# A change to a kernel

A Trainium2 kernel in raw Bass. Each change is traced through the code before it is run; then its result is given, and at the end why.

## The inputs

The reference program's inputs, by name, type and shape:

~~~text
x: float32 [8, 256, 1024]
ctx_4096: float32 [8, 256, 1024]
pos_BxS2: int32 [8, 256]
mask_BxSxS2_ik0: int32 [8, 256, 256]
L0_xattn_Wq: float32 [1024, 4096]
L0_xattn_Wk: float32 [1024, 1024]
L0_xattn_Wv: float32 [1024, 1024]
L0_xattn_Wo: float32 [4096, 1024]
L0_ffn_qweight: int32 [128, 1024]
L0_ffn_qzeros: int32 [8, 128]
L0_ffn_scales: float32 [8, 1024]
L0_ffn_bias: float32 [1024]
~~~

## The kernel

This version passes the check below. Parts that the changes do not touch are left out, as marked.

~~~python
from contextlib import ExitStack
import numpy as np
import concourse.bass as bass
from concourse import mybir
ALU = mybir.AluOpType
ACT = mybir.ActivationFunctionType
F32 = mybir.dt.float32
F32R = mybir.dt.float32r
I32 = mybir.dt.int32
U8 = mybir.dt.uint8
AX = mybir.AxisListType
P = 128
E = 1024
KT = E // P
B, S = 8, 256
H, KVH, D = 32, 8, 128
HD2 = D // 2
HALVES = 2
HB = B // HALVES
HT = HB * S
TT = HT // P
CT = 512
NW = 512
# ... lines 24 to 31 left out
BITS = 4
NIB = 32 // BITS
GS = 128
L_M1, L_M7, L_M5, L_M2, L_M6, A11, A22 = range(7)
M1, M7, M4, M5, M3, M2, M6 = range(7)
BK_S, BK_Q, BK_T, BK_O = (0, 4), 2, 4, 6
# ... lines 38 to 43 stand in the diff
    steps = np.arange(0, D, 2, dtype=np.float32) / np.float32(D)
    inv_freq = np.float32(1) / np.power(THETA, steps.astype(np.float64)).astype(np.float32)
    freqs = np.arange(MAX_POS, dtype=np.float32)[:, None] * inv_freq[None]
# ... lines 47 to 49 left out
def build(nc, x, ctx_t, x_tiles, x_pieces, pos, mask, wq, wk, wv, wo, qweight, qzeros, scales, bias, table, ident, out):
    x_rows = x.rearrange("b s e -> (b s) e").rearrange("(r p) e -> r p e", p=P)
    o_rows = out.rearrange("b s e -> (b s) e").rearrange("(r p) e -> r p e", p=P)
    mask_rows = mask.rearrange("(h b) (q p) k -> h p b q k", p=P, b=HB)
    with ExitStack() as stack:
        def sem(name):
            return stack.enter_context(nc.semaphore(name))
        def dram(name, shape):
            return nc.dram_tensor(name, shape, F32, kind="Internal").ap()
        def sb(name, shape, dt):
            return stack.enter_context(nc.sbuf_tensor(name, shape, dt))
        identity = sb("identity", [P, P], F32)
        xring = [sb(f"xring{i}", [P, E], F32) for i in range(2)]
        wraw = [sb(f"wraw{i}", [P, E], F32) for i in range(2)]
        idx = sb("idx", [P, 2 * TT], I32)
        idx_neg = sb("idx_neg", [P, 2 * TT], I32)
        stats = sb("stats", [P, 2 * TT, 2, 6], F32)
        mean_var = sb("mean_var", [P, 2 * TT, 2], F32)
        ln_tmp = sb("ln_tmp", [P, 4, 2 * TT], F32)
        inv_std = sb("inv_std", [P, 2 * TT], F32)
# ... lines 70 to 72 left out
        ps = stack.enter_context(nc.psum_tensor("ps", [P, 8, NW], F32))
        with ExitStack() as early:
            def sb_ab(name, shape, dt):
                return early.enter_context(nc.sbuf_tensor(name, shape, dt))
# ... lines 77 to 81 left out
            scores = sb_ab("scores", [P, HB * 2 * NW], F32)
            probs = sb_ab("probs", [P, 2, 2, 2, S], F32)
            rope_tmp = sb_ab("rope_tmp", [P, 2, NW], F32)
# ... lines 85 to 88 left out
            ahead = [sb_ab(f"ahead{i}", [P, E], F32) for i in range(2)]
        with ExitStack() as late:
            def sb_c(name, shape, dt):
# ... lines 92 to 103 stand in the diff
        xc_dram = dram("xc_scratch", [8, P, 2, CT])
# ... lines 105 to 110 stand in the diff
        probs_t = [q_t[:, 4096 + i * 2048:6144 + i * 2048].rearrange("p (l a k n) -> p l a k n", l=2, a=4, k=2)
                   for i in range(2)]
# ... lines 113 to 115 left out
        score_v = scores[:, 0:2 * E].rearrange("p (r j n) -> p r j n", r=2, j=2)
        squares = [scores[:, i * E:(i + 1) * E] for i in range(2)]
        mask_add = scores[:, 2 * E:4 * E].rearrange("p (b n) -> p b n", b=HB)
        cring = [scores[:, i * E:(i + 1) * E].rearrange("p (k c) -> p k c", k=KT) for i in range(2)]
        cring_wv = [scores[:, i * E:(i + 1) * E].rearrange("p (a c) -> p a c", a=2) for i in range(2)]
# ... lines 121 to 124 left out
        x_tile = [b.rearrange("p (k t) -> p k t", k=KT) for b in xbuf]
        next_raw = [b[:, :].rearrange("p (k t) -> p k t", k=2) for b in (*xring, *ahead)]
# ... lines 127 to 129 left out
        rope_half = [rope_tmp, s_buf[:, 0:2 * NW].rearrange("p (a n) -> p a n", a=2)]
        moments = [probs[:, :, :, :, :].rearrange("p a b c k -> p (a b c k)").rearrange("p (i t) -> p i t", i=2),
                   scores[:, 2 * E:4 * E].rearrange("p (i t) -> p i t", i=2)]
        moment_rows = o_buf[0:2 * TT, 0, 0, :, :].rearrange("t a k -> t (a k)").rearrange("t (i p) -> t i p", p=P)[:, 0:2, :]
        rope_q = o_buf[:, :, :, :, :].rearrange("p a b c k -> p a (b c k)").rearrange("p c (w t) -> p c w t", w=2)
# ... lines 135 to 144 stand in the diff
        x_in = [sem(f"x_in{i}") for i in range(4)]
        raw_in = [sem(f"raw_in{i}") for i in range(2)]
# ... lines 147 to 150 left out
        right_in = [sem(f"right_in{i}") for i in range(2)]
# ... lines 152 to 154 left out
        dense_in, bias_in = sem("dense_in"), sem("bias_in")
# ... lines 156 to 160 left out
        out_stored = sem("out_stored")
# ... lines 162 to 167 left out
        ln_chain, ln_var, ln_root, ln_ready = sem("ln_chain"), sem("ln_var"), sem("ln_root"), sem("ln_ready")
# ... lines 169 to 177 left out
        av_done, o_copied, comb_done = sem("av_done"), sem("o_copied"), sem("comb_done")
        left_hi, left_lo = sem("left_hi"), sem("left_lo")
# ... lines 180 to 189 stand in the diff
                lh, ll = left(k)
                rh, rl = right(k)
                eng.matmul(dst, lh, rh, start=(k == first), stop=False)
                eng.matmul(dst, lh, rl, start=False, stop=False)
                mm = eng.matmul(dst, ll, rh, start=False, stop=(k == last))
            return mm
        def hold(eng):
            eng.sem_inc(held, 1)
# ... lines 198 to 203 left out
        def row_tile(r):
            tset, half, bb, qt = r // 8, r // 4 % 2, r // 2 % 2, r % 2
            return (half * HB + bb * 2 + tset) * 2 + qt
        M_LEFT = (L_M1, L_M7, A22, L_M5, A11, L_M2, L_M6)
        RIGHT_SUMS = {M1: ALU.add, M7: ALU.add, M4: ALU.subtract, M3: ALU.subtract, M6: ALU.add}
        EVEN, ODD = 0, 8
        M_TO = {M1: ((ODD, 1, ALU.add),),
                M7: ((EVEN, 0, ALU.add),),
                M4: ((EVEN, 0, ALU.add), (ODD, 0, ALU.add)),
                M5: ((EVEN, 0, ALU.subtract), (EVEN, 1, ALU.add)),
                M3: ((EVEN, 1, ALU.add), (ODD, 1, ALU.add)),
                M2: ((ODD, 0, ALU.add), (ODD, 1, ALU.subtract)),
                M6: ((ODD, 1, ALU.add),)}
        def spared(m):
            return len(M_TO[m]) == 2, sum(len(M_TO[i]) == 2 for i in range(m))
        def rights_in(s):
            n = s // 2 + 1
            return (n + min(n, PAIRS // 2)) * 16
        def sums_before(s):
# ... lines 223 to 229 stand in the diff
            def load_ring(item):
                if item >= 2:
# ... lines 232 to 234 left out
                elif item >= C_WV0:
# ... lines 236 to 239 left out
            def load_head(i, src):
                if i >= 2:
                    sp.wait_ge(w_lo, i - 1)
                sp.dma_start(w_raw[i % 2], src).then_inc(raw_in[i % 2], 16)
            def load_rows(t):
                if t >= 2:
                    sp.wait_ge(ln_chain, 2 * t - 2)
                sp.dma_start(xring[t % 2][:, :], x_rows[t]).then_inc(x_in[t % 2], 16)
            def load_piece(i):
                if i < 2:
                    sp.wait_ge(ln_chain, 4 * TT)
# ... lines 251 to 378 left out
            def attention(G, half, first=False, last=False, switch=False):
                g, nh = (0, 1) if switch else (G - half * 8 + 1, half)
                for u8 in range(UPG):
# ... lines 382 to 391 left out
                    if 0 <= j < 2 and not last:
                        src = wq[(2 * (p + 2) + j) % H] if switch else wq[G * 4 + (2 * par + 4 + j - 32 * half)]
# ... lines 394 to 439 left out
            def load_right(s):
# ... lines 441 to 452 left out
                elif m == M4:
                    sp.dma_start(blocks, wo[p, :, :, 0:NW].rearrange("j d c -> d j c")).then_inc(right_in[s % 2], 16)
                elif m == M3:
                    sp.dma_start(blocks, wo[p, :, :, NW:E].rearrange("j d c -> d j c")).then_inc(right_in[s % 2], 16)
                elif m == M5:
                    sp.dma_start(raw[:, 0:NW], wo[p, 1, :, NW:E]).then_inc(right_in[s % 2], 16)
                else:
                    sp.dma_start(raw[:, 0:NW], wo[p, 0, :, 0:NW]).then_inc(right_in[s % 2], 16)
# ... lines 461 to 467 left out
            for s in range(4, STEPS):
# ... lines 469 to 475 left out
                if s < 20:
                    r = (s - 4 + 8) % 16
                    sp.dma_start(rows[:, r, :], x_rows[row_tile(r)]).then_inc(rows_in[r // 8], 16)
                if s == 20:
                    sp.dma_start(packed, qweight).then_inc(dense_in, 16)
                if s == 21:
# ... lines 482 to 503 stand in the diff
            def kv_bank(k):
                if k >= 4:
# ... lines 506 to 509 left out
                return ps[:, BK_KV[k % 4], :]
            def value_unit(k, items=None, first=False):
                t = k % TT
                bank = kv_bank(k)
                for i in range(KT):
# ... lines 515 to 518 left out
                    mm = products(pe, bank, lambda i: [act_v[:, l, i, t * P:(t + 1) * P] for l in range(2)],
                                  lambda i: [wv_parts[:, i, l, :] for l in range(2)], [i], 0, KT - 1)
                mm.then_inc(kv_done, 1)
            def key_unit(k, head):
# ... lines 523 to 525 left out
                products(pe, kv_bank(k), lambda i: [wq_t[:, head % 2, i, l, :] for l in range(2)],
                         lambda i: [act_v[:, l, i, c * CT:(c + 1) * CT] for l in range(2)],
                         range(KT), 0, KT - 1).then_inc(kv_done, 1)
            def table_fill(f):
# ... lines 530 to 534 left out
                for i in range(4):
                    mm = pe.transpose(ps[:, BK_T + f % 2, i * P:(i + 1) * P],
# ... lines 537 to 560 left out
            def query(pair, i, part, m, pieces=None):
# ... lines 562 to 566 left out
                for k0 in (4 * part, 4 * part + 2):
                    if pieces is not None:
                        pe.wait_ge(next_lo, pieces + k0 // 2 + 1)
                    mm = products(pe, ps[:, BK_Q + j, :], lambda k: [wq_t[:, j, k, l, :] for l in range(2)],
# ... lines 571 to 574 left out
            def score(G, u8, first=False, fresh=False):
# ... lines 576 to 585 left out
                for j in range(2):
                    for qt in range(2):
                        q0 = b % 2 * S + qt * P
                        mm = products(pe, ps[:, BK_S[u8 % 2] + j, qt * S:(qt + 1) * S],
# ... lines 590 to 606 left out
            def turn(u8):
# ... lines 608 to 613 left out
                for kt in range(2):
                    bank = ps[:, tail_bank(u8) + kt, :].rearrange("p (a n i) -> p n a i", a=4, n=4)
                    for j in range(2):
                        for qt in range(2):
                            mm = pe.transpose(bank[:, 2 * j + qt], probs[:, par, j, qt, kt * P:(kt + 1) * P], identity[:, :])
# ... lines 619 to 661 left out
            def block_step(m, p, s, slot):
                pe.wait_ge(left_lo, s + 1)
                pe.wait_ge(right_lo, s + 1)
                ends = isinstance(p, int) and p == PAIRS - 1
                begins = isinstance(p, int) and p == 0
                onto = m == M7
                for i in range(8):
                    if begins:
                        if m > 0:
                            pe.wait_ge(m_out, 8 * (m - 1) + i + 1)
# ... lines 672 to 677 left out
                    lh, ll = [a_parts[:, slot, l, i * P:(i + 1) * P] for l in range(2)]
                    rh, rl = [b_parts[:, slot, l, :] for l in range(2)]
                    dst = ps[:, i, :]
                    pe.matmul(dst, lh, rh, start=(begins and not onto), stop=False, skip_group_check=True)
                    pe.matmul(dst, lh, rl, start=False, stop=False, skip_group_check=True)
                    mm = pe.matmul(dst, ll, rh, start=False, stop=ends, skip_group_check=True)
                    if i == 7:
                        mm.then_inc(step_done, 1)
                    elif ends:
                        mm.then_inc(m_done, 1)
            for m in range(7):
                block_step(m, 0, m * PAIRS, 0)
                with pe.Fori(0, 7) as h:
# ... lines 691 to 726 stand in the diff
                act.wait_ge(c_in[item % 2], (item // 2 + 1) * 16)
                if C_WV1 <= item < C_H1 or item >= C_WV0:
                    a = item - (C_WV1 if item < C_H1 else C_WV0)
                    act.wait_ge(kv_done, V_H0_N0 + TT if item < C_H1 else V_H1_N1 + TT)
                    act.activation(wv_parts[:, 2 * a:2 * a + 2, 0, :], cring_wv[item % 2], ACT.Copy).then_inc(c_hi, 1)
# ... lines 732 to 735 left out
                act.activation(act_v[:, 0, :, t * P:(t + 1) * P], cring[item % 2], ACT.Copy).then_inc(c_hi, 1)
            def head_hi(i, count, freed=None):
# ... lines 738 to 740 left out
                act.activation(wq_t[:, i % 2, :, 0, :], w_raw[i % 2], ACT.Copy).then_inc(w_hi, 1)
            def value_hi(k):
# ... lines 743 to 745 left out
                act.activation(kv_out[k % 4][:, 0, :], ps[:, BK_KV[k % 4], :], ACT.Copy).then_inc(kv_hi, 1)
            def store_unit(k):
                act.wait_ge(kv_lo, k + 1)
                src = kv_out[k % 4].bitcast(F32)
                if is_value(k):
                    t = k % TT
                    n = 1 if V_H0_N1 <= k < K_H1 else 0
                    b, kt = (HB if k >= V_H1_N1 else 0) + t // 2, t % 2
                    dst = v_dram[b, :, kt, :, n * NW:(n + 1) * NW]
                else:
                    half, u = (0, k - K_H0) if k < V_H0_N1 else (1, k - K_H1)
                    dst = k_dram[u // 2, half * 2 + u % 2]
# ... lines 758 to 854 left out
            def tail_high(u8):
                act.wait_ge(tail_turned, u8 - 3)
                act.wait_ge(av_done, TAIL + (u8 - 5))
                for kt in range(2):
                    bank = (BK_Q if u8 < 7 else BK_S[1]) + kt
# ... lines 860 to 922 left out
                attention(G)
            attention(7, switch=True)
# ... lines 925 to 940 stand in the diff
                    else:
                        act.wait_ge(step_done, (m + 1) * PAIRS)
                    act.activation(spare[:, i, :], ps[:, i, :], ACT.Copy).then_inc(m_spared, 1)
            for s in range(2, STEPS):
                step_hi(s)
                if s % PAIRS == 0:
# ... lines 947 to 971 stand in the diff
            def ring_lo(item):
                dve.wait_ge(c_hi, item + 1)
                if C_WV1 <= item < C_H1 or item >= C_WV0:
                    a = item - (C_WV1 if item < C_H1 else C_WV0)
                    dst, hi, src = (wv_parts[:, 2 * a:2 * a + 2, 1, :], wv_parts[:, 2 * a:2 * a + 2, 0, :],
                                    cring_wv[item % 2])
                else:
                    t = item % TT if item < TT else item - C_H1
                    dst, hi, src = (act_v[:, 1, :, t * P:(t + 1) * P], act_v[:, 0, :, t * P:(t + 1) * P],
                                    cring[item % 2])
                dve.tensor_tensor(dst, src, hi.bitcast(F32), ALU.subtract).then_inc(c_lo, 1)
            def head_lo(i):
                dve.wait_ge(w_hi, i + 1)
                dve.tensor_tensor(wq_t[:, i % 2, :, 1, :], w_raw[i % 2], wq_t[:, i % 2, :, 0, :].bitcast(F32),
                                  ALU.subtract).then_inc(w_lo, 1)
            def value_lo(k):
                dve.wait_ge(kv_hi, k + 1)
                dve.tensor_tensor(kv_out[k % 4][:, 1, :], ps[:, BK_KV[k % 4], :], kv_out[k % 4][:, 0, :].bitcast(F32),
                                  ALU.subtract).then_inc(kv_lo, 1)
            def rotate(tmp, bank, c, done):
                dve.tensor_tensor(tmp[:, 0, :], ps[:, bank, :], rope[:, c, 0, :], ALU.mult)
                dve.tensor_tensor(tmp[0:HD2, 1, :], ps[HD2:D, bank, :], rope[HD2:D, c, 1, :], ALU.mult)
                dve.tensor_tensor(tmp[HD2:D, 1, :], ps[0:HD2, bank, :], rope[0:HD2, c, 1, :],
                                  ALU.mult).then_inc(done, 1)
# ... lines 996 to 1138 left out
            def step_lo(s):
                dve.wait_ge(left_hi, s + 1)
                dve.tensor_tensor(a_parts[:, s % 2, 1, :], xring[s % 2][:, :], a_parts[:, s % 2, 0, :].bitcast(F32),
                                   ALU.subtract).then_inc(left_lo, 1)
# ... lines 1143 to 1160 left out
            def tail_low(u8):
                for kt in range(2):
                    dve.wait_ge(tail_hi, 2 * (u8 - 4) + kt + 1)
                    bank = (BK_Q if u8 < 7 else BK_S[1]) + kt
                    hi, lo = [probs_t[u8 % 2][:, l, :, kt, :] for l in range(2)]
# ... lines 1166 to 1234 left out
            def product_out(m):
                two, before = spared(m)
                for i in range(8):
                    if two:
                        dve.wait_ge(m_spared, 8 * before + i + 1)
                    elif i < 7:
                        dve.wait_ge(m_done, 7 * m + i + 1)
                    else:
                        dve.wait_ge(step_done, (m + 1) * PAIRS)
                    base, n, op = M_TO[m][0]
                    dst = rows[:, base + i, n * NW:(n + 1) * NW]
                    if op == ALU.add:
                        dve.tensor_tensor(dst, ps[:, i, :], dst, ALU.add).then_inc(m_out, 1)
                    else:
                        dve.tensor_tensor(dst, dst, ps[:, i, :], ALU.subtract).then_inc(m_out, 1)
            def product_again(m, i):
                base, n, op = M_TO[m][1]
# ... lines 1252 to 1277 stand in the diff
                    if m == M1:
                        dve.wait_ge(rows_in[1], 8 * 16)
                    if m == M7:
                        dve.wait_ge(rows_in[0], 8 * 16)
                    product_out(m)
                step_lo(s)
                if s > PAIRS and 2 <= s % PAIRS < 6:
                    if spared(s // PAIRS - 1)[0]:
                        for i in range(2):
                            product_again(s // PAIRS - 1, 2 * (s % PAIRS - 2) + i)
# ... lines 1288 to 1333 stand in the diff
                for t in range(TT):
                    i = half * TT + t
                    pool.indirect_dma_start(gathered[:, t, :], None, table,
                                            bass.IndirectOffsetOnAxis(ap=idx[:, i:i + 1], axis=0)).then_inc(table_in, 16)
            def rope_sum(tmp, wait, value, done):
                pool.wait_ge(wait, value)
                pool.tensor_tensor(tmp[:, 0, :], tmp[:, 0, :], tmp[:, 1, :], ALU.add).then_inc(done, 1)
# ... lines 1341 to 1352 left out
            def centre_piece(i):
# ... lines 1354 to 1356 left out
                pool.tensor_tensor(x_pair[i % 4], x_pair[i % 4], mean, ALU.subtract).then_inc(x_centred, 1)
            def centre_tile(t):
                pool.wait_ge(x_in[t % 4], (10 if t % 4 < 2 else 2) * 16 + (t // 4 + 1) * 16)
                mean = moments[0][:, 0, t * P:(t + 1) * P].rearrange("p (a t) -> p a t", a=1).broadcast_to([P, KT, P])
                pool.tensor_tensor(x_tile[t % 4], x_tile[t % 4], mean, ALU.subtract).then_inc(x_centred, 1)
# ... lines 1362 to 1382 left out
            def turned_lo(G, u8):
                pool.wait_ge(pt_hi, G * UPG + (u8 + 1))
                hi, lo = [probs_t[u8 % 2][:, l, :, :, :].rearrange("p a k n -> p (a k n)") for l in range(2)]
# ... lines 1386 to 1398 left out
            def step_lo(s):
                pool.wait_ge(right_hi, s + 1)
                pool.tensor_tensor(b_parts[:, s % 2, 1, :], wraw[s % 2][:, 0:NW], b_parts[:, s % 2, 0, :].bitcast(F32),
                                  ALU.subtract).then_inc(right_lo, 1)
            def right_summed(s):
# ... lines 1404 to 1407 left out
                one, two = wraw[s % 2][:, 0:NW], wraw[s % 2][:, NW:E]
                if m == M4:
                    one, two = two, one
                pool.tensor_tensor(wraw[s % 2][:, 0:NW], one, two, RIGHT_SUMS[m]).then_inc(right_sum, 1)
            def attention(G, first=False, last=False):
                for u8 in range(UPG):
# ... lines 1414 to 1427 left out
                    if last and u8 in (5, 6):
                        step_lo(u8 - 5)
# ... lines 1430 to 1434 left out
                attention(G)
            attention(7)
# ... lines 1437 to 1442 stand in the diff
                if s + 1 < STEPS:
                    right_summed(s + 1)
# ... lines 1445 to 1454 stand in the diff
    x = np.asarray(inputs["x"])
    tiles = x.reshape(HALVES * TT, P, KT, P)[:TT].transpose(0, 3, 2, 1)
    pieces = x.reshape(HALVES, 2, CT, KT // 2, 2, P)[1].transpose(0, 2, 4, 3, 1).reshape(KT, P, 2, CT)
    laid = {**inputs, "x_tiles": tiles, "x_pieces": pieces}
    a = {name: np.asarray(laid[name]) for name in _INS}
    a["ctx_4096"] = a["ctx_4096"].reshape(HALVES * TT, P, KT, P).transpose(0, 3, 2, 1)
    a["pos_BxS2"] = a["pos_BxS2"].reshape(HALVES * TT, P).T
    a["L0_xattn_Wq"] = a["L0_xattn_Wq"].reshape(KT, P, H, D).transpose(2, 1, 0, 3)
    a["L0_xattn_Wk"] = a["L0_xattn_Wk"].reshape(KT, P, KVH, D).transpose(2, 1, 0, 3)
# ... lines 1464 to 1479 left out
~~~

## The check

Each version is built for the chip and then run in the instruction-level simulator with its race detector on. The run must end, and the outputs must be finite and agree with the reference within bounds. A version can fail by a data race, a semaphore race, a deadlock, NaN or inf, wrong values, a read of memory that it has not written, or a refusal by the build. The simulator fills memory that was never written with NaN and refuses most reads of bytes that still belong to an earlier tile. The race detector takes semaphore waits and drains, with what follows from them, as order. Queue order serves between TensorE's matmuls and transposes, except in the row-tile case below; on another engine it does not order a compute instruction's write after an earlier compute instruction's read, whatever the distance. It also counts as data races, when nothing orders them, two engines on one PSUM bank and 32-partition quadrant, reads included; two matmuls from different row tiles of one tiling mode into one bank and quadrant; and two Pool instructions in which different Q7 cores both read or both write the same 16 partitions, the cores being counted from each operand's start partition. A wait on an engine's compute instruction covers its earlier compute instructions. Most reads of SBUF or PSUM bytes last written under another tensor's name are refused, padding included.

## Change 1, to the kernel above

~~~diff
--- before.py
+++ after.py
@@ -38,6 +38,9 @@
 BK_KV = (6, 7, 0, 1)
 UNITS_A = 64
 V_H0_N0, K_H0, V_H0_N1, V_H1_N1, K_H1, V_H1_N0 = 0, 8, 24, 32, 40, 56
+D_M1, D_M2, D_M6, D_M7, D_M4, D_M5, D_M3 = range(7)
+D_RIGHT = (4, 5, 1, 2, 3, 0, 6)
+KS = KT // 2
 TILES = ((0, 0), (1, 0), (0, 1), (1, 1))
 C_H0, C_WV1, C_H1, C_WV0 = 0, 8, 12, 20
 def rope_table():
@@ -92,12 +95,14 @@
                 return late.enter_context(nc.sbuf_tensor(name, shape, dt))
             a_parts = sb_c("a_parts", [P, 2, 2, E], F32R)
             b_parts = sb_c("b_parts", [P, 2, 2, NW], F32R)
-            dense = sb_c("dense", [P, 4, E], F32)
+            left_c = sb_c("left_c", [P, KS, E], F32)
             rows = sb_c("rows", [P, 16, E], F32)
-            w_parts = sb_c("w_parts", [P, KT, 2, E], F32R)
-            zero_words = sb_c("zero_words", [P, E // NIB], I32)
+            turned = sb_c("turned", [P, 8 * E], F32)
+            left_b = sb_c("left_b", [P, KS, E], F32)
+            left_m = sb_c("left_m", [P, 2, E], F32)
             bias_rows = sb_c("bias_rows", [P, E], F32)
             spare = sb_c("spare", [P, 8, NW], F32)
+            xn = sb_c("xn", [P, 4, E], F32)
         k_dram = dram("k_scratch", [KVH, B // 2, P, 2, CT])
         v_dram = dram("v_scratch", [B, P, 2, 2, KVH * D])
         mean_dram = dram("mean_scratch", [2, HALVES * HT])
@@ -105,6 +110,8 @@
         rope_dram = dram("rope_scratch", [HALVES, 2, P, 2, CT])
         left_dram = dram("left_scratch", [7, HALVES * PAIRS, P, 2, S])
         sq_dram = dram("sq_scratch", [4, P, 4, S])
+        y_dram = dram("y_scratch", [2, KT, P, E])
+        w_dram = dram("w_scratch", [KS, P, 7, NW])
         act_v = act_t[:, :].rearrange("p (l k t) -> p l k t", l=2, k=KT)
         wv_parts = q_t[:, :].rearrange("p (k l c) -> p k l c", k=KT, l=2)
         q_parts = q_t[:, 0:4096].rearrange("p (c j l t) -> p c j l t", c=2, j=2, l=2)
@@ -135,10 +142,14 @@
         s_sums = s_buf[:, :].rearrange("p (o t) -> p o t", o=5)
         w_raw = [b[:, :].rearrange("p (k d) -> p k d", k=KT) for b in wraw]
         mask_i = o_buf[:, :, :, :, :].bitcast(I32).rearrange("p a b c k -> p a b c k")
-        packed, scale_rows = dense[:, 0, :].bitcast(I32), dense[:, 1, :]
-        zeros_f, w_full = dense[:, 2, :].bitcast(I32), dense[:, 3, :]
-        xn = [dense[:, i, :] for i in range(4)]
-        x2t = [a_parts[:, i, :, :].rearrange("p l (k t) -> p l k t", k=KT) for i in range(2)]
+        packed, scale_rows = turned[:, 0:E].bitcast(I32), turned[:, E:2 * E]
+        zeros_f = turned[:, 2 * E:3 * E].bitcast(I32)
+        w_pair = turned[:, 3 * E:5 * E].rearrange("p (h c) -> p h c", h=2)
+        w_sums = turned[:, 5 * E:7 * E].rearrange("p (o c) -> p o c", o=4)
+        zero_words = turned[:, 7 * E:7 * E + E // NIB].bitcast(I32)
+        turned_v = turned[:, :].rearrange("p (b k r i) -> p r k b i", b=4, k=KT, r=8)
+        turned_s = turned[:, :].rearrange("p (b k n) -> p k b n", b=4, k=KT)
+        main = [left_m[:, 0, :], left_m[:, 1, :], xring[0][:, :], xring[1][:, :]]
         ident_in, pos_in, mask_in = sem("ident_in"), sem("pos_in"), sem("mask_in")
         c_in = [sem(f"c_in{i}") for i in range(2)]
         wv_in = [sem(f"wv_in{i}") for i in range(4)]
@@ -180,10 +191,15 @@
         right_sum, right_hi, right_lo = sem("right_sum"), sem("right_hi"), sem("right_lo")
         step_done, m_done, m_out = sem("step_done"), sem("m_done"), sem("m_out")
         m_spared, m_added = sem("m_spared"), sem("m_added")
-        z_step, dq_step, wf_full, wf_hi, wf_lo = sem("z_step"), sem("dq_step"), sem("wf_full"), sem("wf_hi"), sem("wf_lo")
-        y_norm, y_done, y_hi, y_lo = sem("y_norm"), sem("y_done"), sem("y_hi"), sem("y_lo")
+        c_ld, b_ld, m_ld = [[sem(f"{n}_ld{k}") for k in range(KS)] for n in "cbm"]
+        w_made, w_summed, w_stored = sem("w_made"), sem("w_summed"), sem("w_stored")
+        y_norm, y_pool, y_turned, even_stored = sem("y_norm"), sem("y_pool"), sem("y_turned"), sem("even_stored")
+        odd_stored = [sem(f"odd_stored{k}") for k in range(KS)]
+        s1_made, left_summed, c_less = sem("s1_made"), sem("left_summed"), sem("c_less")
+        d_copied, d_out, u_added, biased, biased_v = (sem("d_copied"), sem("d_out"), sem("u_added"), sem("biased"),
+                                                      sem("biased_v"))
+        z_step, dq_step = sem("z_step"), sem("dq_step")
         held = sem("held")
-        ffn_done, ffn_added, biased = sem("ffn_done"), sem("ffn_added"), sem("biased")
         block = stack.enter_context(nc.Block())
         def products(eng, dst, left, right, ks, first, last):
             for k in ks:
@@ -223,7 +239,25 @@
             m, p = s // PAIRS, s % PAIRS
             return sum(PAIRS for i in range(m) if i in RIGHT_SUMS) + (p if m in RIGHT_SUMS else 0)
         STEPS = 7 * PAIRS
-        DENSE_AT = (25, 28, 34, 37, 40, 43, 54, 57)
+        DENSE_AT = (25, 27, 35, 37, 43, 45, 54, 56)
+        SUMS_AT = (28, 38, 46, 57)
+        EVEN_AT = (91, 92, 93, 94, 95, 102, 103, 104)
+        BIAS_AT = (93, 94, 95, 96, 101, 104, 107, 110)
+        END = STEPS + 7 * KS
+        def dense_part(s):
+            return (s - STEPS) // KS, (s - STEPS) % KS
+        def dense_left(d, k):
+            if d == D_M1:
+                return left_c[:, k, :]
+            return left_b[:, k, :] if d == D_M5 else main[k]
+        def bank_ready(eng, d, i):
+            if i < 7:
+                eng.wait_ge(m_done, 7 * (7 + d) + i + 1)
+            else:
+                eng.wait_ge(step_done, STEPS + (d + 1) * KS)
+        def store_turned(eng, tset, kt, a, done):
+            eng.dma_start(y_dram[tset, kt].rearrange("(b i) (a n) -> a i b n", b=4, a=4)[a],
+                          turned_s[32 * a:32 * a + 32, kt]).then_inc(done, 16)
         @block.sync
         def _(sp):
             sp.dma_start(identity[:, :], ident).then_inc(ident_in, 16)
@@ -482,22 +516,76 @@
                     sp.dma_start(scale_rows, scales.rearrange("r (a n) -> r a n", a=1).broadcast_to([KT, P // KT, E])
                                  ).then_inc(dense_in, 16)
                 if s == 22:
-                    sp.dma_start(zero_words[:, :],
+                    sp.dma_start(zero_words,
                                  qzeros.rearrange("g (a w) -> g a w", a=1).broadcast_to([KT, P // KT, E // NIB])
                                  ).then_inc(dense_in, 16)
                 if s == 23:
                     sp.dma_start(bias_rows[:, :], bias.rearrange("(a n) -> a n", a=1).broadcast_to([P, E])
                                  ).then_inc(bias_in, 16)
-            for r in range(16):
-                if r < 15:
-                    sp.wait_ge(ffn_added, 2 * r + 2)
-                    sp.dma_start(o_rows[row_tile(r)], rows[:, r, :]).then_inc(out_stored, 16)
-                else:
-                    for n in range(2):
-                        sp.wait_ge(ffn_added, 2 * r + n + 1)
-                        sp.dma_start(o_rows[row_tile(r)][:, n * NW:(n + 1) * NW], rows[:, r, n * NW:(n + 1) * NW]
-                                     ).then_inc(out_stored, 16)
-            sp.wait_ge(out_stored, 17 * 16)
+                if s - 5 in SUMS_AT:
+                    k = SUMS_AT.index(s - 5)
+                    sp.wait_ge(w_summed, 4 * k + 4)
+                    sp.dma_start(w_dram[k, :, 0:4, :], w_sums).then_inc(w_stored, 16)
+                    sp.dma_start(w_dram[k, :, 4, :], w_pair[:, 0, 0:NW]).then_inc(w_stored, 16)
+                    sp.dma_start(w_dram[k, :, 5:7, :], w_pair[:, 1, :].rearrange("p (o c) -> p o c", o=2)
+                                 ).then_inc(w_stored, 16)
+                if 107 <= s < 111:
+                    sp.wait_ge(y_turned, 8)
+                    for kt in (2 * (s - 107), 2 * (s - 107) + 1):
+                        for a in range(4):
+                            store_turned(sp, 0, kt, a, even_stored)
+            def dense_right(s):
+                d, k = dense_part(s)
+                sp.wait_ge(right_lo, s - 1)
+                sp.dma_start(wraw[s % 2][:, 0:NW], w_dram[k, :, D_RIGHT[d], :]).then_inc(right_in[s % 2], 16)
+            def dense_main(s, tset, kt, free):
+                sp.wait_ge(left_lo, free)
+                sp.dma_start(main[s % KS], y_dram[tset, kt]).then_inc(m_ld[s % KS], 16)
+            def store_half(r, n):
+                sp.dma_start(o_rows[row_tile(r)][:, n * NW:(n + 1) * NW], rows[:, r, n * NW:(n + 1) * NW]
+                             ).then_inc(out_stored, 16)
+            sp.wait_ge(even_stored, 32 * 16)
+            sp.wait_ge(w_stored, 12 * 16)
+            for s in range(STEPS, END):
+                d, k = dense_part(s)
+                if d == D_M1:
+                    sp.dma_start(left_c[:, k, :], y_dram[0, k]).then_inc(c_ld[k], 16)
+                elif d == D_M2:
+                    dense_main(s, 0, KS + k, s - 3)
+                elif d == D_M6:
+                    if k == 0:
+                        dense_right(s)
+                        sp.wait_ge(y_turned, 16)
+                        for j in range(2):
+                            for kt in (j, KS + j):
+                                for a in range(4):
+                                    store_turned(sp, 1, kt, a, odd_stored[j])
+                    sp.wait_ge(odd_stored[k], 8 * 16)
+                    dense_main(s, 1, k, s - 3)
+                    sp.dma_start(left_b[:, k, :], y_dram[1, KS + k]).then_inc(b_ld[k], 16)
+                elif d == D_M7:
+                    dense_main(s, 1, k, s - 3)
+                elif d == D_M4:
+                    dense_main(s, 1, KS + k, s - 3)
+                elif d == D_M3:
+                    dense_main(s, 0, KS + k, s - 7)
+                if s != STEPS + D_M6 * KS:
+                    dense_right(s)
+                if d == D_M4:
+                    for i in (2 * k, 2 * k + 1):
+                        sp.wait_ge(d_out, i + 1)
+                        store_half(i, 0)
+                if d == D_M3:
+                    for i in (2 * k, 2 * k + 1):
+                        sp.wait_ge(d_out, 24 + i + 1)
+                        store_half(8 + i, 0)
+            for i in range(8):
+                sp.wait_ge(d_out, 32 + i + 1)
+                store_half(8 + i, 1)
+            for i in range(8):
+                sp.wait_ge(d_out, 40 + i + 1)
+                store_half(i, 1)
+            sp.wait_ge(out_stored, 32 * 16)
         @block.tensor
         def _(pe):
             pe.wait_ge(ident_in, 16)
@@ -691,36 +779,31 @@
                     block_step(m, None, h * 2 + (m * PAIRS + 1), 1)
                     block_step(m, None, h * 2 + (m * PAIRS + 2), 0)
                 block_step(m, PAIRS - 1, m * PAIRS + PAIRS - 1, 1)
-            def y_fill(f):
-                r = f // 2
-                pe.wait_ge(y_norm, r + 1)
-                if f < 2:
-                    pe.wait_ge(m_out, 48 + f + 1)
-                else:
-                    pe.wait_ge(y_lo, f - 1)
-                for i in range(4):
-                    k = 4 * (f % 2) + i
-                    mm = pe.transpose(ps[:, f % 2, i * P:(i + 1) * P], xn[r % 4][:, k * P:(k + 1) * P], identity[:, :])
-                mm.then_inc(y_done, 1)
-            def dense(r):
-                pe.wait_ge(y_lo, 2 * r + 2)
-                for n in range(2):
-                    bank = 2 + 2 * (r % 2) + n
-                    if r < 2:
-                        pe.wait_ge(m_out, 48 + bank + 1)
-                    else:
-                        pe.wait_ge(ffn_added, 2 * (r - 2) + n + 1)
-                    products(pe, ps[:, bank, :], lambda k: [x2t[r % 2][:, l, k, :] for l in range(2)],
-                             lambda k: [w_parts[:, k, l, n * NW:(n + 1) * NW] for l in range(2)],
-                             range(KT), 0, KT - 1).then_inc(ffn_done, 1)
-            pe.wait_ge(wf_lo, KT)
-            for f in range(4):
-                y_fill(f)
-            for r in range(16):
-                dense(r)
-                if r + 2 < 16:
-                    y_fill(2 * (r + 2))
-                    y_fill(2 * (r + 2) + 1)
+            def dense_step(s):
+                d, k = dense_part(s)
+                pe.wait_ge(left_lo, s + 1)
+                pe.wait_ge(right_lo, s + 1)
+                onto = d in (D_M2, D_M4, D_M3)
+                for i in range(8):
+                    if k == 0:
+                        if d == D_M1:
+                            pe.wait_ge(m_out, 48 + i + 1)
+                        elif d == D_M2:
+                            pe.wait_ge(d_copied, i + 1)
+                        else:
+                            pe.wait_ge(d_out, 8 * (d - 2) + i + 1)
+                    lh, ll = [a_parts[:, s % 2, l, i * P:(i + 1) * P] for l in range(2)]
+                    rh, rl = [b_parts[:, s % 2, l, :] for l in range(2)]
+                    dst = ps[:, i, :]
+                    pe.matmul(dst, lh, rh, start=(k == 0 and not onto), stop=False, skip_group_check=True)
+                    pe.matmul(dst, lh, rl, start=False, stop=False, skip_group_check=True)
+                    mm = pe.matmul(dst, ll, rh, start=False, stop=(k == KS - 1), skip_group_check=True)
+                    if i == 7:
+                        mm.then_inc(step_done, 1)
+                    elif k == KS - 1:
+                        mm.then_inc(m_done, 1)
+            for s in range(STEPS, END):
+                dense_step(s)
         @block.scalar
         def _(act):
             def ring_hi(item):
@@ -925,16 +1008,13 @@
             with act.Fori(8, 15) as G:
                 attention(G)
             attention(15, last=True)
-            def dense_hi(i):
-                if i == 0:
+            def product_copied(m, n):
+                if n > 0:
+                    act.wait_ge(m_added, 8 * n)
+                else:
                     for s in range(2):
                         act.wait_ge(o_stored[s], 32 * 32)
                     act.wait_ge(sums_stored, 64 * 16)
-                act.wait_ge(wf_full, i + 1)
-                act.activation(w_parts[:, i, 0, :], w_full, ACT.Copy).then_inc(wf_hi, 1)
-            def product_copied(m, n):
-                if n > 0:
-                    act.wait_ge(m_added, 8 * n)
                 for i in range(8):
                     if i < 7:
                         act.wait_ge(m_done, 7 * m + i + 1)
@@ -947,25 +1027,40 @@
                     two, n = spared(s // PAIRS - 1)
                     if two:
                         product_copied(s // PAIRS - 1, n)
-                if s - 1 in DENSE_AT:
-                    dense_hi(DENSE_AT.index(s - 1))
-                if s == 92:
+                if s == 90:
                     act.wait_ge(ln_var, 2)
                     act.activation(ln_tmp[:, 1, 0:8], ln_tmp[:, 0, 0:8], ACT.Sqrt).then_inc(ln_root, 1)
-            def dense_fill_hi(f):
-                r, k = f // 2, 4 * (f % 2)
-                act.wait_ge(y_done, f + 1)
-                if r < 2:
-                    act.wait_ge(step_done, STEPS - 1 + r)
+            def dense_hi(s):
+                d, k = dense_part(s)
+                act.wait_ge(step_done, s - 1)
+                if d == D_M1:
+                    act.wait_ge(c_ld[k], 16)
+                elif d in (D_M2, D_M4):
+                    act.wait_ge(m_ld[k], (1 if d == D_M2 else 4) * 16)
+                elif d == D_M5:
+                    act.wait_ge(s1_made, k + 1)
                 else:
-                    act.wait_ge(ffn_done, 2 * (r - 1))
-                act.activation(x2t[r % 2][:, 0, k:k + 4, :], ps[:, f % 2, :].rearrange("p (k t) -> p k t", k=4),
-                               ACT.Copy).then_inc(y_hi, 1)
-            for f in range(32):
-                dense_fill_hi(f)
-                if f == 11:
+                    act.wait_ge(left_summed, (0, 0, 0, KS, 0, 0, 2 * KS)[d] + k + 1)
+                act.activation(a_parts[:, s % 2, 0, :].rearrange("p (r a i) -> p a r i", r=8, a=4),
+                               dense_left(d, k).rearrange("p (a r i) -> p a r i", r=8, a=4), ACT.Copy).then_inc(left_hi, 1)
+                act.wait_ge(right_in[s % 2], rights_in(s))
+                act.activation(b_parts[:, s % 2, 0, :], wraw[s % 2][:, 0:NW], ACT.Copy).then_inc(right_hi, 1)
+            for s in range(STEPS, END):
+                dense_hi(s)
+                if s == STEPS + 2:
                     act.wait_ge(ln_var, 3)
                     act.activation(ln_tmp[:, 1, 8:16], ln_tmp[:, 0, 8:16], ACT.Sqrt).then_inc(ln_root, 1)
+                if s == STEPS + KS:
+                    act.wait_ge(m_added, 32)
+                    for i in range(8):
+                        bank_ready(act, D_M1, i)
+                        act.activation(spare[:, i, :], ps[:, i, :], ACT.Copy).then_inc(d_copied, 1)
+                if s == STEPS + KS + 2:
+                    act.wait_ge(y_turned, 16)
+                    for j in range(2, KS):
+                        for kt in (j, KS + j):
+                            for a in range(4):
+                                store_turned(act, 1, kt, a, odd_stored[j])
         @block.vector
         def _(dve):
             chain = [0]
@@ -1252,26 +1347,26 @@
                 dst = rows[:, base + i, n * NW:(n + 1) * NW]
                 dve.tensor_tensor(dst, dst, spare[:, i, :], op).then_inc(m_added, 1)
             def dense_full(i):
-                if i > 0:
-                    dve.wait_ge(wf_lo, i)
-                dve.tensor_scalar(w_full.bitcast(I32), packed, BITS * i, 2 ** BITS - 1, ALU.logical_shift_right,
-                                  ALU.bitwise_and).then_inc(dq_step, 1)
+                w = w_pair[:, i % 2, :]
+                if i % 2 == 0 and i > 0:
+                    dve.wait_ge(w_stored, 3 * i // 2 * 16)
+                dve.tensor_scalar(w.bitcast(I32), packed, BITS * (i // 2 + KS * (i % 2)), 2 ** BITS - 1,
+                                  ALU.logical_shift_right, ALU.bitwise_and).then_inc(dq_step, 1)
                 dve.wait_ge(dq_step, 2 * i + 1)
-                dve.tensor_tensor(w_full, w_full.bitcast(I32), zeros_f, ALU.subtract).then_inc(dq_step, 1)
+                dve.tensor_tensor(w, w.bitcast(I32), zeros_f, ALU.subtract).then_inc(dq_step, 1)
                 dve.wait_ge(dq_step, 2 * i + 2)
-                dve.tensor_tensor(w_full, w_full, scale_rows, ALU.mult).then_inc(wf_full, 1)
-            def dense_lo(i):
-                dve.wait_ge(wf_hi, i + 1)
-                dve.tensor_tensor(w_parts[:, i, 1, :], w_full, w_parts[:, i, 0, :].bitcast(F32),
-                                  ALU.subtract).then_inc(wf_lo, 1)
-            def y_normalize(r):
-                if r >= 4:
-                    dve.wait_ge(y_done, 2 * (r - 4) + 2)
-                dve.tensor_scalar(xn[r % 4].rearrange("p (j r) -> p j r", j=NIB),
+                dve.tensor_tensor(w, w, scale_rows, ALU.mult).then_inc(w_made, 1)
+            def y_normalize(eng, dst, r, done):
+                eng.tensor_scalar(dst.rearrange("p (j r) -> p j r", j=NIB),
                                   rows[:, r, :].rearrange("p (r j) -> p j r", j=NIB),
-                                  mean_var[:, r, 0:1], inv_std[:, r:r + 1], ALU.subtract, ALU.mult).then_inc(y_norm, 1)
+                                  mean_var[:, r, 0:1], inv_std[:, r:r + 1], ALU.subtract, ALU.mult).then_inc(done, 1)
+            def turn_row(src, r):
+                dve.transpose(turned_v[:, r % 8], src.rearrange("p (k b i) -> p k b i", k=KT, b=4)).then_inc(y_turned, 1)
             def row_stats(r):
                 tile_stats(r, rows[:, r, :])
+            def half_stats(r, n):
+                dve.bn_stats(stats[:, r, n, :], rows[:, r, n * NW:(n + 1) * NW]).then_inc(ln_chain, 1)
+                chain[0] += 1
             for s in range(2, STEPS):
                 if s % PAIRS == 1 and s > PAIRS:
                     m = s // PAIRS - 1
@@ -1288,46 +1383,98 @@
                 if s == 24:
                     dve.wait_ge(dense_in, 48)
                     for i in range(NIB):
-                        dve.tensor_scalar(zeros_f.rearrange("p (w i) -> p w i", i=NIB)[:, :, i], zero_words[:, :],
+                        dve.tensor_scalar(zeros_f.rearrange("p (w i) -> p w i", i=NIB)[:, :, i], zero_words,
                                           BITS * i, 2 ** BITS - 1, ALU.logical_shift_right,
                                           ALU.bitwise_and).then_inc(z_step, 1)
                 if s == 25:
                     dve.wait_ge(z_step, NIB)
                 if s in DENSE_AT:
                     dense_full(DENSE_AT.index(s))
-                if s - 1 in DENSE_AT:
-                    dense_lo(DENSE_AT.index(s - 1))
                 if 82 <= s < 90:
                     row_stats(s - 82)
-                if s == 92:
+                if s == 90:
                     inverse_std(1, 0, 8)
-                if 94 <= s < 98:
-                    y_normalize(s - 94)
-            product_out(M6)
-            def dense_fill_lo(f):
-                r, k = f // 2, 4 * (f % 2)
-                dve.wait_ge(y_hi, f + 1)
-                dve.tensor_tensor(x2t[r % 2][:, 1, k:k + 4, :], ps[:, f % 2, :].rearrange("p (k t) -> p k t", k=4),
-                                  x2t[r % 2][:, 0, k:k + 4, :].bitcast(F32), ALU.subtract).then_inc(y_lo, 1)
-            for f in range(4):
-                dense_fill_lo(f)
-            for r in range(16):
-                if 1 <= r < 4:
-                    for t in range(5 + 3 * r, min(8 + 3 * r, 16)):
-                        row_stats(t)
-                if r == 4:
+                if s in EVEN_AT:
+                    r = EVEN_AT.index(s)
+                    if r == 0:
+                        dve.wait_ge(w_stored, 12 * 16)
+                    if r >= 4:
+                        dve.wait_ge(y_turned, r - 3)
+                    y_normalize(dve, xn[:, r % 4, :], r, y_norm)
+                    dve.wait_ge(y_norm, r + 1)
+                    turn_row(xn[:, r % 4, :], r)
+                if 102 <= s < 110:
+                    half_stats(8 + s - 102, 0)
+            def dense_lo(s):
+                d, k = dense_part(s)
+                dve.wait_ge(left_hi, s + 1)
+                hi, lo = [a_parts[:, s % 2, l, :].rearrange("p (r a i) -> p a r i", r=8, a=4) for l in range(2)]
+                dve.tensor_tensor(lo, dense_left(d, k).rearrange("p (a r i) -> p a r i", r=8, a=4), hi.bitcast(F32),
+                                  ALU.subtract).then_inc(left_lo, 1)
+            def dense_sum(s):
+                d, k = dense_part(s)
+                if d == D_M6:
+                    dve.wait_ge(s1_made, k + 1)
+                    dve.tensor_tensor(main[k], left_b[:, k, :], left_c[:, k, :], ALU.subtract).then_inc(left_summed, 1)
+                elif d == D_M7:
+                    dve.wait_ge(m_ld[k], 3 * 16)
+                    dve.tensor_tensor(main[k], left_c[:, k, :], main[k], ALU.subtract).then_inc(left_summed, 1)
+                elif d == D_M5:
+                    dve.tensor_tensor(left_c[:, k, :], left_c[:, k, :], left_b[:, k, :], ALU.subtract).then_inc(c_less, 1)
+                elif d == D_M3:
+                    dve.wait_ge(c_less, k + 1)
+                    dve.wait_ge(m_ld[k], 5 * 16)
+                    dve.tensor_tensor(main[k], main[k], left_c[:, k, :], ALU.add).then_inc(left_summed, 1)
+            def dense_out(d):
+                for i in range(8):
+                    bank_ready(dve, d, i)
+                    if d == D_M6:
+                        dve.wait_ge(d_copied, i + 1)
+                        dst = spare[:, i, :]
+                    elif d == D_M2:
+                        dve.wait_ge(biased, i + 1)
+                        dst = rows[:, EVEN + i, 0:NW]
+                    elif d == D_M3:
+                        dve.wait_ge(u_added, 16 + i + 1)
+                        dst = rows[:, EVEN + i, NW:E]
+                    elif d == D_M4:
+                        dve.wait_ge(u_added, 8 + i + 1)
+                        dst = rows[:, ODD + i, 0:NW]
+                    else:
+                        dve.wait_ge(u_added, i + 1)
+                        dst = rows[:, ODD + i, NW:E]
+                    dve.tensor_tensor(dst, ps[:, i, :], dst, ALU.add).then_inc(d_out, 1)
+            for s in range(STEPS, END):
+                d, k = dense_part(s)
+                if k == 1:
+                    if d == D_M1:
+                        product_out(M6)
+                    elif d > D_M2:
+                        dense_out(d - 1)
+                dense_lo(s)
+                if s + 1 < END:
+                    dense_sum(s + 1)
+                if s == STEPS + 1:
+                    for r in range(8, 16):
+                        half_stats(r, 1)
+                elif s == STEPS + 2:
                     inverse_std(2, 8, 8)
-                for n in range(2):
-                    dve.wait_ge(ffn_done, 2 * r + n + 1)
-                    if n == 0:
-                        dve.wait_ge(biased, r + 1)
-                    dst = rows[:, r, n * NW:(n + 1) * NW]
-                    dve.tensor_tensor(dst, ps[:, 2 + 2 * (r % 2) + n, :], dst, ALU.add).then_inc(ffn_added, 1)
-                if r + 2 < 16:
-                    dense_fill_lo(2 * (r + 2))
-                    dense_fill_lo(2 * (r + 2) + 1)
-                if r + 4 < 16:
-                    y_normalize(r + 4)
+                elif s == STEPS + 3:
+                    dve.wait_ge(even_stored, 32 * 16)
+                    for r in range(8, 12):
+                        y_normalize(dve, xn[:, r % 4, :], r, y_norm)
+                elif s == STEPS + 4:
+                    for r in range(8, 12):
+                        dve.wait_ge(y_norm, r + 1)
+                        turn_row(xn[:, r % 4, :], r)
+                elif s == STEPS + 5:
+                    for r in range(12, 16):
+                        dve.wait_ge(y_pool, r - 11)
+                        turn_row(left_b[:, r % 4, :], r)
+                elif s in (STEPS + 6, STEPS + 7):
+                    for r in (2 * (s - STEPS), 2 * (s - STEPS) + 1):
+                        dve.tensor_tensor(rows[:, r, :], rows[:, r, :], bias_rows[:, :], ALU.add).then_inc(biased_v, 1)
+            dense_out(D_M3)
         @block.gpsimd
         def _(pool):
             def gather(half):
@@ -1437,6 +1584,23 @@
             with pool.Fori(8, 15) as G:
                 attention(G)
             attention(15, last=True)
+            def weight_sum(k, j):
+                if j == 0:
+                    pool.wait_ge(w_made, 2 * k + 2)
+                r11, r12 = w_pair[:, 0, 0:NW], w_pair[:, 0, NW:E]
+                r21, r22 = w_pair[:, 1, 0:NW], w_pair[:, 1, NW:E]
+                one, two = ((r12, r11), (r22, w_sums[:, 0, :]), (r22, r12), (r21, w_sums[:, 1, :]))[j]
+                if j in (1, 3):
+                    pool.wait_ge(w_summed, 4 * k + j)
+                pool.tensor_tensor(w_sums[:, j, :], one, two, ALU.subtract).then_inc(w_summed, 1)
+            def add_bias(r):
+                if r == 0:
+                    pool.wait_ge(bias_in, 16)
+                pool.tensor_tensor(rows[:, r, :], rows[:, r, :], bias_rows[:, :], ALU.add).then_inc(biased, 1)
+            def y_normalize(eng, dst, r, done):
+                eng.tensor_scalar(dst.rearrange("p (j r) -> p j r", j=NIB),
+                                  rows[:, r, :].rearrange("p (r j) -> p j r", j=NIB),
+                                  mean_var[:, r, 0:1], inv_std[:, r:r + 1], ALU.subtract, ALU.mult).then_inc(done, 1)
             right_summed(2)
             for s in range(2, STEPS):
                 step_lo(s)
@@ -1445,10 +1609,50 @@
                 if s in (3, 4, 6, 7):
                     q = 62 + (s - 3) // 3
                     combine(q, q % 2, s % 3)
-            pool.wait_ge(bias_in, 16)
-            for r in range(16):
-                pool.wait_ge(y_norm, r + 1)
-                pool.tensor_tensor(rows[:, r, :], rows[:, r, :], bias_rows[:, :], ALU.add).then_inc(biased, 1)
+                for j in range(4):
+                    if s - j in SUMS_AT:
+                        weight_sum(SUMS_AT.index(s - j), j)
+                if s in BIAS_AT:
+                    r = BIAS_AT.index(s)
+                    pool.wait_ge(y_norm, r + 1)
+                    add_bias(r)
+            def first_sum(k):
+                pool.wait_ge(m_ld[k], 2 * 16)
+                pool.wait_ge(b_ld[k], 16)
+                pool.tensor_tensor(left_b[:, k, :], left_b[:, k, :], main[k], ALU.add).then_inc(s1_made, 1)
+            def add_second(i, dst):
+                pool.wait_ge(d_out, 8 + i + 1)
+                pool.tensor_tensor(dst, dst, spare[:, i, :], ALU.add).then_inc(u_added, 1)
+            for s in range(STEPS, END):
+                d, k = dense_part(s)
+                step_lo(s)
+                if s == STEPS + 2:
+                    pool.wait_ge(ln_ready, 3)
+                    for r in range(12, 14):
+                        y_normalize(pool, left_b[:, r % 4, :], r, y_pool)
+                elif s == STEPS + 3:
+                    for r in range(14, 16):
+                        y_normalize(pool, left_b[:, r % 4, :], r, y_pool)
+                elif STEPS + 4 <= s < STEPS + 8:
+                    pool.wait_ge(y_norm, 8 + s - STEPS - 3)
+                    add_bias(8 + s - STEPS - 4)
+                elif s == STEPS + 8:
+                    first_sum(0)
+                    first_sum(1)
+                elif s in (STEPS + 9, STEPS + 10):
+                    first_sum(s - STEPS - 7)
+                elif d == D_M7:
+                    if k == 0:
+                        pool.wait_ge(biased, 12)
+                        pool.wait_ge(biased_v, 4)
+                    for i in (2 * k, 2 * k + 1):
+                        add_second(i, rows[:, ODD + i, NW:E])
+                elif d == D_M4:
+                    for i in (2 * k, 2 * k + 1):
+                        add_second(i, rows[:, ODD + i, 0:NW])
+                elif d == D_M5:
+                    for i in (2 * k, 2 * k + 1):
+                        add_second(i, rows[:, EVEN + i, NW:E])
 _INS = ["x", "ctx_4096", "x_tiles", "x_pieces", "pos_BxS2", "mask_BxSxS2_ik0", "L0_xattn_Wq", "L0_xattn_Wk", "L0_xattn_Wv",
         "L0_xattn_Wo", "L0_ffn_qweight", "L0_ffn_qzeros", "L0_ffn_scales", "L0_ffn_bias"]
 def laid_out(inputs):
~~~

### Trace

**Step 1. Hunks in order.**
- Constants: product order D_M1..D_M3, D_RIGHT, KS = 4.
- Late SBUF: dense, w_parts and zero_words go. left_c, turned, left_b, left_m and xn come.
- DRAM scratch: y_dram and w_dram are added.
- Views: packed, scale_rows, zeros_f, w_pair, w_sums and zero_words lie in turned; main is left_m plus xring.
- Semaphores: wf_*, ffn_*, y_hi and y_lo go; c_ld, b_ld, m_ld, s1_made, left_summed, d_out, u_added and others come.
- Helpers: bank_ready, dense_left and store_turned; END = 112 + 28 = 140.
- SP: stores w_dram and y_dram, reloads them, stores outputs by halves.
- PE: dense_step over eight banks.
- Act: dense_hi, the M1 copy to spare, the Sqrt placements, odd stores.
- DVE: dense_full, half_stats, turns, dense_sum, dense_out.
- Pool: weight_sum, add_bias, first_sum, add_second, some y_normalize.

**Step 2. Is the product scheme right?** w_sums are r12-r11, r22-T1, r22-r12 and r21-T2. D_RIGHT picks r11, r21, T2, T3, r21-T2, T1, r22. The lefts are A11, A12, S1-A11, A11-A21, A22, S1, and A12+(A11-S1). M2, M4 and M3 accumulate onto M1, M7 and M5. `spare` holds P1, then P1+P6. The four output blocks come out as the Winograd sums, so the arithmetic holds.

**Step 3. Space.** The new late tensors are 16+8+16+64+32+16+8+4+16+16 = 196 KiB = 200704 bytes. The printed common tensors add 512+8192+8192+64+64+768+128+256+64 = 18240, giving 218944 bytes. The Trainium skill's SBUF page gives 224 KiB active (229376) and about 208 KiB (212992) once the descriptor scratch is reserved. The sum fits the first and exceeds the second by 5952. The scratch reserved in this build, and lines 70 to 72, are not printed, so a refusal is possible and stays open.

**Step 4. w_pair reuse.** dense_full(2) waits `w_stored` for 3\*2//2\*16 = 48, and dense_full(6) for 144. Each k stores three DMAs after `sp.wait_ge(w_summed, 4 * k + 4)`. The DVE chain waits dq_step 2i+1 and 2i+2. weight_sum(k, 0) waits w_made 2k+2. These agree.

**Step 5. PSUM counts.** bank_ready waits m_done 49+7d+i+1 for i < 7, else step_done 112+4(d+1). d_out runs M2 to 8, M6 to 16, M7 to 24, M4 to 32, M5 to 40, M3 to 48. PE at k = 0 waits 8(d-2)+i+1, the previous product's evacuation. M2 waits d_copied. All banks are handed over in order.

**Step 6. half_stats at s = 113.** DVE runs `product_out(M6)`, writing rows 8..15, columns NW:E, with m_out 49..56. It then runs dense_lo(113), then `half_stats(r, 1)` reading the same bytes. Which wait covers the writes? dense_lo waits left_hi 114. Act gave that after step_done 112 and c_ld[1]. Only PE step 112 waits for m_out 49 and up, and that shows in step_done 113. No printed wait joins the two, and the VectorE page says its pipeline drain is not a read-after-write guarantee. This is a possible data race; eight DVE instructions lie between each write and its read.

**Step 7. Turn and store.** y_normalize, y_norm wait, transpose; xn reuse waits y_turned r-3. Odd turns follow `dve.wait_ge(even_stored, 32 * 16)`. SP reads y_dram after even_stored 512, or after odd_stored[k] 128. The 32 by 32 block indices agree with the `(a r i)` to `(r a i)` reorder in dense_hi. left_b rows 12 to 15 are turned before SP reloads left_b, through `sp.wait_ge(y_turned, 16)`.

**Step 8. Main slots.** M2, M6, M7 and M4 loads wait left_lo s-3, which covers step s-4, the slot's last use. M3 waits s-7, covering M4's step s-8. m_ld counts 1 to 5 follow the loads. The left_c overwrite for M5 follows M7's read through left_summed, Act and left_hi.

**Step 9. M1 and M2 by hand.** s = 112: Act waits step_done 111 and c_ld[0]; DVE dense_lo follows left_hi 113; Pool step_lo waits right_hi 113. PE waits m_out 49 and up, which DVE supplies at s = 113 before its dense_lo. s = 116: M2 needs d_copied, which Act gives after dense_hi(116). Both proceed.

**Step 10. M6, first trip, s = 112 + 2\*4 = 120.** Who makes its left operand in time?
- DVE at s = 119 calls dense_sum(120): `dve.wait_ge(s1_made, k + 1)`, so s1_made >= 1, before it increments left_summed.
- Act in dense_hi(120) waits left_summed >= 0+0+1 = 1. Only after the left activation does it run the right one, whose `then_inc(right_hi, 1)` brings right_hi to 121.
- Pool at s = 120 first runs `step_lo(s)`: `pool.wait_ge(right_hi, s + 1)`, that is 121.
- Only after that does Pool reach `elif s == STEPS + 8: first_sum(0)`, the sole source of s1_made.

**Step 11. Can the ring of step 10 open?** Does another instruction raise s1_made? Only first_sum does, and no earlier branch calls it: s = 116..119 run add_bias. Is right_hi one ahead? It counts one per step: 113 belongs to step 112 and 121 to step 120. Act emits left before right in one in-order stream. The inputs of first_sum are not the obstacle: SP issues main[0] and left_b[0] after left_lo 117 and the odd stores. So Pool waits for Act, Act for DVE, and DVE for a later Pool instruction. The ring closes on every schedule.

**Step 12. Remaining places.** Output stores wait d_out i+1, 24+i+1, 32+i+1 and 40+i+1 and total 32 DMAs. They come after the ring and do not change it.

**Step 13. Weighing.** The ring at s = 120 is certain: right_hi 121 needs left_summed 1, which needs s1_made 1, which needs Pool past its wait for right_hi 121. The unordered rows read at s = 113 is possible and could be reported earlier; the space total is open. The forecast is that the run hangs at the first step of M6.

Verdict before the run: it deadlocks (chance of passing: 5 in 100).

### Result

The version failed with a data race.

~~~text
RaceCondition: Single-core race (core 0)
READ(rows) without proper synchronization with prior op WRITE(rows) which is DVE instruction #2436, but this READ is only synchronized with DVE instructions through #2434.
Prior Instruction I-12085 : DVE TensorTensor wait:S[m_done]>=43 out=[dt.float32@rows_set+8704:[[16384, 128], [1, 512]]] in=[dt.float32@ps_set:[[4096, 128], [1, 512]], dt.float32@rows_set+8704:[[16384, 128], [1, 512]]] op=AluOpType.add  update:S[m_out]++1
Current Instruction I-12102 : DVE BNStats out=[dt.float32@stats_set+102:[[192, 128], [1, 6]]] in=[dt.float32@rows_set+8704:[[16384, 128], [1, 512]]]  update:S[ln_chain]++1
~~~

## Trying a fix

Step 6 found this race: write #2436 is `product_out(M6)` at i = 0 (`m_done` 43), the BNStats is `half_stats(8, 1)`, both at `rows` offset 8704, and order reaches only #2434. A wait for `m_out` 56 is missing. Step 10's ring is mended too.

~~~diff
--- before.py
+++ after.py
@@ -1456,4 +1456,5 @@
                     dense_sum(s + 1)
                 if s == STEPS + 1:
+                    dve.wait_ge(m_out, 56)
                     for r in range(8, 16):
                         half_stats(r, 1)
@@ -1637,6 +1638,7 @@
                     pool.wait_ge(y_norm, 8 + s - STEPS - 3)
                     add_bias(8 + s - STEPS - 4)
+                    if s == STEPS + 7:
+                        first_sum(0)
                 elif s == STEPS + 8:
-                    first_sum(0)
                     first_sum(1)
                 elif s in (STEPS + 9, STEPS + 10):
~~~

`m_out` ends at 7 * 8 = 56, so the new wait covers all eight writes and no later increment exists. `first_sum(0)` now runs at s = 119; its loads need only `right_lo` 119, `left_lo` 117 and the odd stores, all supplied earlier, so the ring opens. `first_sum(1)` to `first_sum(3)` already precede their `step_lo`. The main risk is a further fault after s = 113, which the first run never reached, likely in left-out statistics code. Chance of passing: 83 in 100.

The patched version passed the check.

The run confirms that the patched version passes; it was not run on a chip. The wait for `m_out` 56 cures the race without changing the values, though `half_stats(8, 1)` now also follows the add for row 15. The moved `first_sum(0)` opens the ring by the code, but no run tested that hunk alone. The forecast's risk in left-out statistics code was a guess, and the run showed no such fault.

## Why change 1 failed

The deciding rule is the checker's: waits and drains order, DVE queue order does not. In the kernel before the change `row_stats(8)` followed `ffn_done`, whose matmuls waited for `m_out` 51 and 52.

On a chip harm is unlikely: the VectorE page measured stale same-engine reads for consecutive instructions and found that one intervening DVE instruction removes them; here each write and its read have eight between. `bn_stats` itself was not measured, and the page says AWS's compiler still wants a semaphore.

The trace in hindsight. Step 13 went wrong. Step 6 named the right write and read and the missing `m_out` edge, yet called it "a possible data race", and step 13 ranked it below the ring as something that "could be reported earlier". The checker follows waits and drains, so a pair that neither joins is reported on every schedule, and s = 113 lies before s = 120 in DVE's own stream. The eight instructions between, which matter to the chip, count for nothing there. Step 8 also slips on M2: `main` is first loaded there, and only its two `xring` slots had an earlier use, at steps 110 and 111, so step s-4 is not their last use; the wait still covers it.

The ring of steps 10 and 11 recounts correctly, but the run stopped before it, so the hang itself was not run.

The space question left open in step 3 is settled by the build, which produced a program.

To carry over. When a change puts a read after writes of the same bytes on one engine other than TensorE, find the wait, on the writing instruction or a later compute instruction of that engine, or the drain that orders them; if there is none, this checker reports it with certainty, so rank it by its place in the stream against a later deadlock.
